# A change to a kernel

A Trainium2 kernel in raw Bass. Each change is traced through the code before it is run; then its result is given, and at the end why.

## The inputs

From the reference program:

~~~python
kernel_name = 'mk_perceiver_d1_seqx_r4_d4aa80'
~~~

The reference program's inputs, by name, type and shape:

~~~text
x: float32 [8, 64, 256]
ctx_1024: float32 [8, 1601, 256]
L0_xattn_Wq: float32 [256, 256]
L0_xattn_bq: float32 [256]
L0_xattn_Wk: float32 [256, 256]
L0_xattn_bk: float32 [256]
L0_xattn_Wv: float32 [256, 256]
L0_xattn_bv: float32 [256]
L0_xattn_Wo: float32 [256, 256]
L0_xattn_bo: float32 [256]
L0_xattn_g0: float32 [256]
L0_xattn_b0: float32 [256]
L0_xattn_g1: float32 [256]
L0_xattn_b1: float32 [256]
L0_attn_w_q: float32 [16, 256]
L0_attn_b_q: float32 [16]
L0_attn_w_k: float32 [16, 256]
L0_attn_b_k: float32 [16]
L0_ffn_W1: float32 [8, 256, 1024]
L0_ffn_b1: float32 [8, 1024]
L0_ffn_W2: float32 [8, 1024, 256]
L0_ffn_b2: float32 [8, 256]
L0_ffn_Wr: float32 [256, 8]
L0_ffn_br: float32 [8]
~~~

## The kernel

This version passes the check below. Parts that the changes do not touch are left out, as marked.

~~~python
from contextlib import ExitStack
import concourse.bass as bass
from concourse import mybir
F32 = mybir.dt.float32
BF16 = mybir.dt.bfloat16
ALU = mybir.AluOpType
ACT = mybir.ActivationFunctionType
AX = mybir.AxisListType
ET = mybir.EngineType
EPS = 1e-5
def perceiver_kernel(nc, x, ctx_in, Wq, bq, Wk, bk, Wv, bv, Wo, bo, g0, b0, g1, b1,
                     w_q, b_q, w_k, b_k, W1, fb1, W2, fb2, Wr, br, out):
    NB, SQ, D = x.shape
    SK = ctx_in.shape[1]
    H, DH = 16, D // 16
    P = 128
    KD = D // P
    NT = NB * SQ // P
    T = NB * SQ
    KT = -(-SK // P)
    KL = SK - (KT - 1) * P
    CH = 4
    NC = -(-KT // CH)
    HG = H // 2
    NPJ = HG // 2
    FC = NC - 1
    UG = NPJ * FC + 1
    UB = 2 * UG
    NV = -(-KT // 2)
    NTR = KD * NC
    NKP = 2 * NC
    QR = 6 * DH
    KR = QR + 3
    VW = DH + 1
    RP = 4
    assert KT == FC * CH + 1 and NPJ * P <= 512
    RR = 4
    E_, F_ = W1.shape[0], W1.shape[2]
    FT = F_ // P
    QD = w_q.shape[0]
    def width(c):
        return min(CH * P, SK - c * CH * P)
    def keys(t):
        return min(P, SK - t * P)
    def unit(u):
        if u < UG - 1:
            j, c = divmod(u, FC)
            return [(j, c * CH + t, t) for t in range(CH)]
        return [(j, KT - 1, j) for j in range(NPJ)]
    def ring_free(n, b, first):
        if n >= RP:
            return b * UB + n - RP + 1
        if first:
            return None
        return (b - 1) * UB + max(m for m in range(UB) if m % RP == n) + 1
    ctx = ExitStack()
    with ctx:
        def sb(name, shape, dt=F32):
            return ctx.enter_context(nc.sbuf_tensor(name, shape, dt))
        def sem(name):
            return ctx.enter_context(nc.semaphore(name))
        bank = [ctx.enter_context(nc.psum_tensor(f"bank{n}", [P, 512], F32)) for n in range(8)]
        bkT = [bank[0], bank[1]]
        bkV = [bank[2], bank[1]]
        bkX = [bank[3], bank[4]]
        bkS = [bank[5], bank[6]]
        bkK = [bank[5], bank[6], bank[3], bank[4]]
        bkO = bank[7]
        q_scr = nc.dram_tensor("q_parts", [3, D, T], BF16, kind="Internal").ap()
        k_scr = nc.dram_tensor("k_parts", [3, D, SK], BF16, kind="Internal").ap()
        ident = sb("ident", [P, P])
        identb = sb("identb", [P, P], BF16)
        wq_sb = sb("wq_sb", [P, KD, D])
        wk_sb = sb("wk_sb", [P, KD, D])
        wv_sb = sb("wv_sb", [P, KD, D])
        wo_sb = sb("wo_sb", [P, KD, D])
        wkv = sb("wkv", [P, KD, D])
# ... lines 78 to 82 left out
        x_sb = sb("x_sb", [P, NT, D])
        xn = sb("xn", [P, NT, D])
        xnT = sb("xnT", [P, KD, T])
        qtok = sb("qtok", [P, NT, D])
        st = sb("st", [P, NT, 6])
# ... lines 88 to 95 left out
        bqk = sb("bqk", [QD, 2])
        wr_sb = sb("wr_sb", [P, KD, E_])
        br_row = sb("br_row", [P, E_])
        b1_rows = sb("b1_rows", [E_ * FT, P])
        b1c = sb("b1c", [P, E_ * FT])
        b2_sb = sb("b2_sb", [E_, D])
        iota8 = sb("iota8", [P, E_])
        attn = ExitStack()
        def ab(name, shape, dt=F32):
            return attn.enter_context(nc.sbuf_tensor(name, shape, dt))
        cx = ab("cx", [P, KT, D])
        cxT = ab("cxT", [P, KD, SK])
        kp = [ab(f"kp{n}", [P, KD, SK], BF16) for n in range(3)]
# ... lines 109 to 115 left out
        def setup_sb(name, shape, dt=F32):
            return setup.enter_context(nc.sbuf_tensor(name, shape, dt))
# ... lines 118 to 132 left out
        s4 = sb("s4", [P, NT])
        r4 = sb("r4", [P, NT])
        pblk = sb("pblk", [P, NT, P])
        pT = sb("pT", [P, NT, P])
        lg = sb("lg", [P, NT, E_])
        ex = sb("ex", [P, NT, E_])
        gates = sb("gates", [P, NT, E_])
        gT = sb("gT", [E_, T])
        acc = sb("acc", [P, NT, D])
        w1_sb = [sb(f"w1_sb{n}", [P, KD, F_]) for n in range(2)]
        w2_sb = [sb(f"w2_sb{n}", [P, FT, D]) for n in range(2)]
        hT = sb("hT", [P, FT, T])
        s_const = sem("s_const")
        s_ones = sem("s_ones")
        s_kones = sem("s_kones")
        l_x = sem("l_x")
        l_wk = sem("l_wk")
        l_w = sem("l_w")
# ... lines 151 to 198 left out
        s_iota = sem("s_iota")
# ... lines 200 to 219 left out
        s_att = sem("s_att")
        s_xn3 = sem("s_xn3")
        s_lg = sem("s_lg")
        s_lsub = sem("s_lsub")
        s_lexp = sem("s_lexp")
        s_gate = sem("s_gate")
        s_gT = sem("s_gT")
        s_gTc = sem("s_gTc")
        s_b2 = sem("s_b2")
        l_w1 = [sem(f"l_w1_{n}") for n in range(2)]
        l_w2 = [sem(f"l_w2_{n}") for n in range(2)]
        s_h = sem("s_h")
        s_hT = sem("s_hT")
        s_y = sem("s_y")
        s_acc = sem("s_acc")
        l_out = sem("l_out")
        chain = [0]
        norms = [0]
        def link(dve, ins):
            chain[0] += 1
            ins.then_inc(s_chain, 1)
            dve.wait_ge(s_chain, chain[0])
        def layernorm(dve, dst, src, done=None):
            for t in range(NT):
                ins = dve.bn_stats(st[:, t, :], src[:, t, :])
            link(dve, ins)
            for t in range(NT):
                ins = dve.bn_aggr(mv[:, t, :], st[:, t, :])
            link(dve, ins)
            norms[0] += 1
            dve.tensor_scalar(ve[:, :], mv[:, :, 1], EPS, None, ALU.add).then_inc(s_var, 1)
            dve.wait_ge(s_pow, norms[0])
            link(dve, dve.scalar_tensor_tensor(out=nwt[:, :], in0=rstd[:, :], scalar=-0.5, in1=rstd[:, :],
                                               op0=ALU.mult, op1=ALU.mult))
            link(dve, dve.tensor_tensor(nwt[:, :], nwt[:, :], ve[:, :], ALU.mult))
            link(dve, dve.scalar_tensor_tensor(out=rstd[:, :], in0=nwt[:, :], scalar=1.5, in1=rstd[:, :],
                                               op0=ALU.add, op1=ALU.mult))
            for t in range(NT):
                ins = dve.tensor_scalar(dst[:, t, :], src[:, t, :], mv[:, t, 0:1], rstd[:, t:t + 1],
                                        ALU.subtract, ALU.mult)
                if done is not None:
                    ins.then_inc(done, 1)
            if done is None:
                link(dve, ins)
        def row(n):
            return rows[:, n:n + 1, :].broadcast_to([P, NT, D])
        def pool_pow(pool, n):
            pool.wait_ge(s_var, n)
            pool.tensor_tensor(rstd[:, :], ve[:, :], half[:, :], ALU.pow).then_inc(s_pow, 1)
        def tail_loads(sp):
            for e in range(E_):
                if e >= 2:
                    sp.wait_ge(s_h, FT * (e - 1))
                sp.dma_start(w1_sb[e % 2][:, :, :], W1[e].rearrange("(k p) f -> p k f", p=P)
                             ).then_inc(l_w1[e % 2], 16)
                if e >= 2:
                    sp.wait_ge(s_y, FT * (e - 1))
                sp.dma_start(w2_sb[e % 2][:, :, :], W2[e].rearrange("(f p) d -> p f d", p=P)
                             ).then_inc(l_w2[e % 2], 16)
            sp.wait_ge(s_acc, E_ + 1)
            sp.dma_start(out.rearrange("b s d -> (b s) d").rearrange("(t p) d -> p t d", p=P), acc[:, :, :]
                         ).then_inc(l_out, 16)
            sp.wait_ge(l_out, 16)
        def tail_pool(pool):
            pool.wait_ge(s_qb, NB)
            pool.memset(pblk[:, :, :], 0.0).then_inc(s_pz, 1)
            for e in range(E_):
                pool.memset(iota8[:, e:e + 1], float(e)).then_inc(s_iota, 1)
            pool_pow(pool, 2)
            pool_pow(pool, 3)
            pool_pow(pool, 4)
            pool.wait_ge(s_scc, 1)
            for hb in range(2):
                r = hb * SQ
                pool.affine_select(out=sc[r:r + SQ, :, :], in_=sc[r:r + SQ, :, :], compare_op=ALU.is_ge,
                                   fill=-10000.0, base=0, pattern=[[0, NT], [-1, SQ]],
                                   channel_multiplier=1).then_inc(s_mask, 1)
                pool.wait_ge(s_mask, hb + 1)
            pool_pow(pool, 5)
        def evac_T(act, done):
            for k in range(KD):
                act.wait_ge(s_nT, done + k + 1)
                act.activation(xnT[:, k, :], bank[k][:, :], ACT.Copy).then_inc(s_nTc, 1)
        def tail_act(act):
            act.wait_ge(s_smallT, 1)
            act.activation(wqkT[:, :, :, :].rearrange("p a k q -> p (a k q)"), bank[2][:, 0:2 * KD * QD], ACT.Copy
                           ).then_inc(s_smallc, 1)
            act.activation(b1c[:, :], bank[2][:, P:P + E_ * FT], ACT.Copy).then_inc(s_smallc, 1)
            evac_T(act, 0)
            for n in range(2):
                act.wait_ge(s_wob, n + 1)
                act.activation(o_sb[:, 2 * n:2 * n + 2, :], o_sb[:, 2 * n:2 * n + 2, :], ACT.Gelu
                               ).then_inc(s_gelu, 1)
            evac_T(act, 2)
            act.wait_ge(s_qk, 1)
            act.activation(q2T[:, :], bank[4][0:QD, :], ACT.Identity, bias=bqk[:, 0:1]).then_inc(s_qkc, 1)
            act.wait_ge(s_qk, 2)
            act.activation(k2T[:, :], bank[5][0:QD, :], ACT.Identity, bias=bqk[:, 1:2]).then_inc(s_qkc, 1)
            act.wait_ge(s_sc, 1)
            act.activation(sc[:, :, :].rearrange("p t k -> p (t k)"), bank[6][:, 0:NT * SQ], ACT.Copy,
# ... lines 320 to 323 left out
            act.activation(pT[:, :, :].rearrange("p t k -> p (t k)"), bank[7][:, :], ACT.Copy).then_inc(s_pTc, 1)
            evac_T(act, 4)
            act.wait_ge(s_lsub, 1)
            act.activation(ex[:, :, :], lg[:, :, :], ACT.Exp).then_inc(s_lexp, 1)
            act.wait_ge(s_gT, 1)
            act.activation(gT[:, :], bank[4][0:E_, :], ACT.Copy).then_inc(s_gTc, 1)
            for n in range(E_ * FT):
                act.wait_ge(s_h, n + 1)
                if n >= FT:
                    act.wait_ge(s_y, n - FT + 1)
                act.activation(hT[:, n % FT, :], bank[n % 4][:, :], ACT.Gelu, bias=b1c[:, n:n + 1]
                               ).then_inc(s_hT, 1)
        def transpose_x(pe, ready, at):
            pe.wait_ge(ready, at)
            for k in range(KD):
                for t in range(NT):
                    mm = pe.transpose(bank[k][:, t * P:(t + 1) * P], xn[:, t, k * P:(k + 1) * P], ident[:, :])
                mm.then_inc(s_nT, 1)
        def tail_pe(pe):
            pe.wait_ge(l_small, 16 * 8)
            for a in range(2):
                for k in range(KD):
                    pe.transpose(bank[2][:, (a * KD + k) * QD:(a * KD + k + 1) * QD],
                                 wqk[:, a, k * P:(k + 1) * P], ident[0:QD, 0:QD])
            pe.transpose(bank[2][:, P:P + E_ * FT], b1_rows[:, :], ident[0:E_ * FT, 0:E_ * FT]
                         ).then_inc(s_smallT, 1)
            transpose_x(pe, s_o1, 1)
# ... lines 351 to 374 left out
            for t in range(NT):
                mm = pe.transpose(bank[7][:, t * P:(t + 1) * P], pblk[:, t, :], ident[:, :])
            mm.then_inc(s_pT, 1)
            pe.wait_ge(s_pTc, 1)
            for t in range(NT):
                mm = pe.matmul(bank[2 + t // 2][:, (t % 2) * D:(t % 2 + 1) * D], pT[:, t, :], xn[:, t, :],
                               start=True, stop=True)
                if t % 2:
                    mm.then_inc(s_att, 1)
            transpose_x(pe, s_xn3, NT)
            pe.wait_ge(s_nTc, 6)
            for t in range(NT):
                for k in range(KD):
                    mm = pe.matmul(bank[5][:, t * E_:(t + 1) * E_], xnT[:, k, t * P:(t + 1) * P], wr_sb[:, k, :],
                                   start=(t == 0 and k == 0), stop=(k == KD - 1), skip_group_check=True)
            mm.then_inc(s_lg, 1)
            pe.wait_ge(s_gate, 1)
            for t in range(NT):
                mm = pe.transpose(bank[4][0:E_, t * P:(t + 1) * P], gates[:, t, :], ident[:, :])
            mm.then_inc(s_gT, 1)
            pe.wait_ge(s_gTc, 1)
            for t in range(NT):
                mm = pe.matmul(bank[6 + t // 2][:, (t % 2) * D:(t % 2 + 1) * D], gT[:, t * P:(t + 1) * P], b2_sb[:, :],
                               start=True, stop=True)
            mm.then_inc(s_b2, 1)
            for n in range(E_ * FT + 1):
                if n < E_ * FT:
                    e, f = divmod(n, FT)
                    if f == 0:
                        pe.wait_ge(l_w1[e % 2], 16 * (e // 2 + 1))
                    if n >= 4:
                        pe.wait_ge(s_hT, n - 3)
                    for k in range(KD):
                        mm = pe.matmul(bank[n % 4][:, :], w1_sb[e % 2][:, k, f * P:(f + 1) * P], xnT[:, k, :],
                                       start=(k == 0), stop=(k == KD - 1))
                    mm.then_inc(s_h, 1)
                if n:
                    e, f = divmod(n - 1, FT)
                    if f == 0:
                        pe.wait_ge(l_w2[e % 2], 16 * (e // 2 + 1))
                        pe.wait_ge(s_acc, e)
                    pe.wait_ge(s_hT, n)
                    for t in range(NT):
                        mm = pe.matmul(bank[4 + 2 * (e % 2) + t // 2][:, (t % 2) * D:(t % 2 + 1) * D],
                                       hT[:, f, t * P:(t + 1) * P], w2_sb[e % 2][:, f, :],
                                       start=(f == 0 and t % 2 == 0), stop=(f == FT - 1), skip_group_check=True)
                    mm.then_inc(s_y, 1)
        def tail_dve(dve):
            dve.wait_ge(l_xa, 32)
            link(dve, dve.tensor_tensor(o_sb[:, :, :], o_sb[:, :, :], qtok[:, :, :], ALU.add))
            layernorm(dve, xn, o_sb)
            link(dve, dve.tensor_tensor(xn[:, :, :], xn[:, :, :], row(3), ALU.mult))
            dve.tensor_tensor(xn[:, :, :], xn[:, :, :], row(4), ALU.add).then_inc(s_o1, 1)
            for n in range(2):
                dve.wait_ge(s_wo, n + 1)
                dve.tensor_tensor(o_sb[:, 2 * n:2 * n + 2, :], bank[2 + n][:, :].rearrange("p (t d) -> p t d", t=2),
                                  rows[:, 2:3, :].broadcast_to([P, 2, D]), ALU.add).then_inc(s_wob, 1)
            dve.wait_ge(s_gelu, 2)
            dve.wait_ge(s_o1, 1)
            link(dve, dve.tensor_tensor(o_sb[:, :, :], o_sb[:, :, :], xn[:, :, :], ALU.add))
            layernorm(dve, xn, o_sb)
            link(dve, dve.tensor_tensor(xn[:, :, :], xn[:, :, :], row(5), ALU.mult))
            link(dve, dve.tensor_tensor(xn[:, :, :], xn[:, :, :], row(6), ALU.add))
            link(dve, dve.tensor_tensor(x_sb[:, :, :], x_sb[:, :, :], xn[:, :, :], ALU.add))
# ... lines 439 to 447 left out
            for half in range(2):
                r = slice(half * SQ, (half + 1) * SQ)
                ins = dve.tensor_tensor(pblk[r, :, r], sc[r, :, :],
                                        r4[r, :].unsqueeze(2).broadcast_to([SQ, NT, SQ]), ALU.mult)
            ins.then_inc(s_pblk, 1)
            dve.wait_ge(s_xn2, NT)
            for n in range(2):
                dve.wait_ge(s_att, n + 1)
                ins = dve.tensor_tensor(x_sb[:, 2 * n:2 * n + 2, :], bank[2 + n][:, :].rearrange(
                    "p (t d) -> p t d", t=2), x_sb[:, 2 * n:2 * n + 2, :], ALU.add)
            link(dve, ins)
            layernorm(dve, xn, x_sb, s_xn3)
            dve.wait_ge(s_lg, 1)
            dve.wait_ge(s_iota, E_)
            link(dve, dve.tensor_tensor(lg[:, :, :], bank[5][:, 0:NT * E_].rearrange("p (t e) -> p t e", e=E_),
                                        br_row[:, :].unsqueeze(1).broadcast_to([P, NT, E_]), ALU.add))
            link(dve, dve.tensor_reduce(s4[:, :], lg[:, :, :], AX.X, ALU.max))
            wide = [P, NT, E_]
            dve.tensor_tensor(lg[:, :, :], lg[:, :, :], s4[:, :].unsqueeze(2).broadcast_to(wide),
                              ALU.subtract).then_inc(s_lsub, 1)
            dve.wait_ge(s_lsub, 1)
            link(dve, dve.tensor_scalar(gates[:, :, :], lg[:, :, :], 0.0, -float(E_), ALU.is_ge, ALU.mult))
            link(dve, dve.tensor_tensor(gates[:, :, :], gates[:, :, :],
                                        iota8[:, :].unsqueeze(1).broadcast_to(wide), ALU.add))
            link(dve, dve.tensor_reduce(s4[:, :], gates[:, :, :], AX.X, ALU.min))
            link(dve, dve.tensor_tensor(gates[:, :, :], gates[:, :, :],
                                        s4[:, :].unsqueeze(2).broadcast_to(wide), ALU.is_equal))
            dve.wait_ge(s_lexp, 1)
            link(dve, dve.tensor_reduce(s4[:, :], ex[:, :, :], AX.X, ALU.add))
            link(dve, dve.reciprocal(r4[:, :], s4[:, :]))
            dve.tensor_tensor(gates[:, :, :], gates[:, :, :], r4[:, :].unsqueeze(2).broadcast_to(wide),
                              ALU.mult).then_inc(s_gate, 1)
            dve.wait_ge(s_b2, 1)
            for n in range(2):
                ins = dve.tensor_tensor(acc[:, 2 * n:2 * n + 2, :], bank[6 + n][:, :].rearrange(
                    "p (t d) -> p t d", t=2), x_sb[:, 2 * n:2 * n + 2, :], ALU.add)
            ins.then_inc(s_acc, 1)
            for e in range(E_):
                dve.wait_ge(s_y, FT * (e + 1))
                dve.wait_ge(s_acc, e + 1)
                for t in range(NT):
                    ins = dve.scalar_tensor_tensor(
                        out=acc[:, t, :], in0=bank[4 + 2 * (e % 2) + t // 2][:, (t % 2) * D:(t % 2 + 1) * D],
                        scalar=gates[:, t, e:e + 1], in1=acc[:, t, :], op0=ALU.mult, op1=ALU.add)
                ins.then_inc(s_acc, 1)
        block = ctx.enter_context(nc.Block())
        def proj_order():
            order = []
            for c in range(NC):
                order += [("t", c * KD + kt) for kt in range(KD)]
                if c:
                    order.append(("k", c - 1))
            return order + [("k", NC - 1)] + [("k", NC + c) for c in range(NC)]
        def value_order():
            order, w = [("v", 0), ("o", 0)], 0
            for t in range(1, KT):
                order.append(("v", t))
                while w < min(UG, (UG * t + KT - 5) // (KT - 4)):
                    order.append(("b", w))
                    w += 1
                if t == KT - 3:
                    order.append(("p", 0))
            return order + [("m", 0)]
# ... lines 511 to 523 left out
        def batch_order(first):
            return ([] if first else proj_order() + score_order(1, False)) + value_order() + score_order(0, True)
        TAIL_ORDER = score_order(1, False) + [("o", 0)]
        def over_batches(eng_type, body):
            body(0, True)
            with nc.Fori(1, NB, engines=(eng_type,)) as i:
                body(i, False)
        @block.sync
        def _(sp):
            sp.dma_start(wk_sb[:, :, :], Wk.rearrange("(k p) n -> p k n", p=P)).then_inc(l_wk, 16)
            sp.dma_start(bkc[:, :], bk.rearrange("(k p) -> p k", p=P), allow_slow_non_contiguous=True).then_inc(l_wk, 16)
            sp.dma_start(x_sb[:, :, :], x.rearrange("b s d -> (b s) d").rearrange("(t p) d -> p t d", p=P)
                         ).then_inc(l_x, 16)
            for dst, src in ((wq_sb, Wq), (wv_sb, Wv), (wo_sb, Wo)):
                sp.dma_start(dst[:, :, :], src.rearrange("(k p) n -> p k n", p=P)).then_inc(l_w, 16)
            sp.dma_start(bqc[:, :], bq.rearrange("(k p) -> p k", p=P), allow_slow_non_contiguous=True).then_inc(l_w, 16)
            for n, vec in enumerate((bq, bv, bo, g0, b0, g1, b1)):
                sp.dma_start(rows[:, n, :], vec.rearrange("(a n) -> a n", a=1).broadcast_to([P, D])
                             ).then_inc(l_rows, 16)
            sp.dma_start(wqk[:, 0, :], w_q).then_inc(l_small, 16)
            sp.dma_start(wqk[:, 1, :], w_k).then_inc(l_small, 16)
            sp.dma_start(bqk[:, 0:1], b_q.rearrange("(p a) -> p a", a=1), allow_slow_non_contiguous=True).then_inc(l_small, 16)
            sp.dma_start(bqk[:, 1:2], b_k.rearrange("(p a) -> p a", a=1), allow_slow_non_contiguous=True).then_inc(l_small, 16)
            sp.dma_start(wr_sb[:, :, :], Wr.rearrange("(k p) e -> p k e", p=P)).then_inc(l_small, 16)
            sp.dma_start(br_row[:, :], br.rearrange("(a n) -> a n", a=1).broadcast_to([P, E_])).then_inc(l_small, 16)
            sp.dma_start(b1_rows[:, :], fb1.rearrange("e (f p) -> (e f) p", p=P)).then_inc(l_small, 16)
            sp.dma_start(b2_sb[:, :], fb2).then_inc(l_small, 16)
            def write_keys(i, g, first):
                if g:
                    sp.wait_ge(s_k3, i * NKP + 2 * NC)
                if not first:
                    sp.wait_ge(l_kst[g], i * 96)
                if not g:
                    sp.wait_ge(s_k3, i * NKP + NC)
                for n in range(3):
                    sp.dma_start(k_scr[n, g * P:(g + 1) * P, :], kp[n][:, g, :]).then_inc(l_kw[g], 16)
            def stack_keys(i, g, first):
                if not first:
                    sp.wait_ge(s_pv, i * UB - (1 - g) * UG)
                sp.wait_ge(l_kw[g], i * 48 + 48)
                for slot, part in enumerate((0, 0, 0, 1, 1, 2)):
                    sp.dma_start(kst[slot * DH:(slot + 1) * DH, g * HG:(g + 1) * HG, :],
                                 k_scr[part, g * P:(g + 1) * P, :].rearrange("(h d) n -> d h n", d=DH)
                                 ).then_inc(l_kst[g], 16)
# ... lines 568 to 588 left out
        def _(pool):
            pool.memset(half[:, :], -0.5).then_inc(s_half, 1)
            pool.memset(ident[:, :], 0.0).then_inc(s_const, 1)
            pool.memset(identb[:, :], 0.0).then_inc(s_const, 1)
            pool.wait_ge(s_const, 2)
            for m in (ident, identb):
                pool.affine_select(out=m[:, :], in_=m[:, :], compare_op=ALU.not_equal, fill=1.0, base=0,
                                   pattern=[[-1, P]], channel_multiplier=1).then_inc(s_const, 1)
            pool.wait_ge(s_half, 1)
            pool_pow(pool, 1)
# ... lines 599 to 601 left out
            def body(i, first):
# ... lines 603 to 616 left out
                pool.wait_ge(s_k3, i * NKP + NKP)
                pool.tensor_copy(qb[0:QR, :, :], qst[:, :, bass.ds(i * SQ, SQ)]).then_inc(s_qb, 1)
                if first:
                    pool.wait_ge(s_qb, 1)
# ... lines 621 to 625 left out
        def _(act):
            def load_ctx(b, c):
                full = min(CH, (SK - c * CH * P) // P)
                if full:
                    rows_ = ctx_in[bass.ds(b, 1), c * CH * P:(c * CH + full) * P, :]
                    act.dma_start(cx[:, c * CH:c * CH + full, :],
                                 rows_.rearrange("a (t p) d -> p (a t) d", p=P)).then_inc(l_ctx[c], 16)
                else:
                    act.dma_start(cx[0:KL, KT - 1:KT, :],
                                 ctx_in[bass.ds(b, 1), (KT - 1) * P:SK, :].rearrange("a p d -> p a d")
                                 ).then_inc(l_ctx[c], 16)
            for c in range(NC):
                load_ctx(0, c)
            def body(i, first, order, more):
                for kind, n in order:
                    if kind == "t":
# ... lines 642 to 652 left out
                    elif kind == "k":
# ... lines 654 to 658 left out
                        act.activation(kp[0][:, g, c * CH * P:c * CH * P + w], bkK[n % 4][:, 0:w],
                                       ACT.Identity, bias=bkc[:, g:g + 1]).then_inc(s_k1, 1)
                    elif kind == "m":
                        act.wait_ge(s_mtr, 2 * i + n + 1)
# ... lines 663 to 691 left out
            for n in range(2):
                act.wait_ge(s_xtr, n + 1)
                act.activation(xnT[:, n, :], bank[n][:, :], ACT.Copy).then_inc(s_xT, 1)
            for n in range(2):
                act.wait_ge(s_wtr, n + 1)
# ... lines 697 to 888 left out
        def _(dve):
            dve.wait_ge(l_x, 16)
            layernorm(dve, xn, x_sb, s_xn)
            def body(i, first, order):
                for kind, n in order:
# ... lines 894 to 900 left out
                    elif kind == "k":
# ... lines 902 to 907 left out
                        dve.scalar_tensor_tensor(out=res[:, n % RR, 0:w], in0=bkK[n % 4][:, 0:w],
                                                 scalar=bkc[:, g:g + 1], in1=kp[0][:, g, at],
                                                 op0=ALU.add, op1=ALU.subtract).then_inc(s_res, 1)
                        dve.wait_ge(s_res, i * NKP + n + 1)
                        if c == 0 and not first:
                            dve.wait_ge(l_kw[g], i * 48)
                        dve.tensor_copy(kp[1][:, g, at], res[:, n % RR, 0:w]).then_inc(s_k2, 1)
                    elif kind == "b":
# ... lines 916 to 921 left out
                        else:
                            dve.tensor_reduce(mx[:, g * NPJ:(g + 1) * NPJ, FC],
                                              bkX[n % 2][:, 0:NPJ * KL].rearrange("p (j k) -> p j k", j=NPJ),
                                              AX.X, ALU.max).then_inc(s_mx, 1)
                    elif kind == "p":
                        dve.wait_ge(s_mx, i * UB + (n + 1) * UG)
# ... lines 928 to 958 left out
            dve.wait_ge(l_w, 64)
            dve.tensor_scalar(bqs[:, :], bqc[:, :], DH ** -0.5, None, ALU.mult).then_inc(s_bqs, 1)
            dve.wait_ge(s_qf, 2)
            link(dve, dve.tensor_copy(qp[0][:, :, :], qf[:, :, :]))
# ... lines 963 to 966 left out
            dve.wait_ge(s_qtp, 3)
            dve.tensor_tensor(bkv[:, :], bank[7][:, 0:D], rows[:, 1, :], ALU.add).then_inc(s_qt, 1)
            for n in range(2):
                ins = dve.tensor_tensor(qtok[:, 2 * n:2 * n + 2, :],
                                        bank[n][:, :].rearrange("p (t d) -> p t d", t=2),
                                        rows[:, 0:1, :].broadcast_to([P, 2, D]), ALU.add)
                ins.then_inc(s_qt, 1)
            dve.wait_ge(s_qt, 3)
            link(dve, dve.tensor_tensor(qtok[:, :, :], qtok[:, :, :],
# ... lines 976 to 980 left out
_INS = ["x", "ctx_1024", "L0_xattn_Wq", "L0_xattn_bq", "L0_xattn_Wk", "L0_xattn_bk", "L0_xattn_Wv", "L0_xattn_bv",
# ... lines 982 to 984 left out
def kernel(**inputs):
# ... lines 986 to 991 left out
    for name in _INS:
        a = _np.ascontiguousarray(inputs[name])
        arrays[f"in_{name}"] = a
        args.append(nc.dram_tensor(f"in_{name}", a.shape, _mybir.dt.from_np(a.dtype), kind="ExternalInput").ap())
    shape = inputs["x"].shape
    args.append(nc.dram_tensor("out_0", shape, _mybir.dt.float32, kind="ExternalOutput").ap())
# ... lines 998 to 1001 left out
~~~

## The check

Each version is built for the chip and then run in the instruction-level simulator with its race detector on. The run must end, and the outputs must be finite and agree with the reference within bounds. A version can fail by a data race, a semaphore race, a deadlock, NaN or inf, wrong values, a read of memory that it has not written, or a refusal by the build. The simulator fills memory that was never written with NaN and refuses most reads of bytes that still belong to an earlier tile.

## Change 1, to the kernel above

~~~diff
--- before.py
+++ after.py
@@ -38,6 +38,8 @@
     E_, F_ = W1.shape[0], W1.shape[2]
     FT = F_ // P
     QD = w_q.shape[0]
+    NS = NT + E_ - 1
+    assert NS % 2 == 1
     def width(c):
         return min(CH * P, SK - c * CH * P)
     def keys(t):
@@ -68,6 +70,8 @@
         bkO = bank[7]
         q_scr = nc.dram_tensor("q_parts", [3, D, T], BF16, kind="Internal").ap()
         k_scr = nc.dram_tensor("k_parts", [3, D, SK], BF16, kind="Internal").ap()
+        x_scr = nc.dram_tensor("x_slots", [NS * P, D], F32, kind="Internal").ap()
+        y_scr = nc.dram_tensor("y_slots", [NS * P, D], F32, kind="Internal").ap()
         ident = sb("ident", [P, P])
         identb = sb("identb", [P, P], BF16)
         wq_sb = sb("wq_sb", [P, KD, D])
@@ -99,7 +103,8 @@
         b1_rows = sb("b1_rows", [E_ * FT, P])
         b1c = sb("b1c", [P, E_ * FT])
         b2_sb = sb("b2_sb", [E_, D])
-        iota8 = sb("iota8", [P, E_])
+        iota = sb("iota", [P, NS])
+        iota8 = iota[:, 0:E_]
         attn = ExitStack()
         def ab(name, shape, dt=F32):
             return attn.enter_context(nc.sbuf_tensor(name, shape, dt))
@@ -139,9 +144,29 @@
         gates = sb("gates", [P, NT, E_])
         gT = sb("gT", [E_, T])
         acc = sb("acc", [P, NT, D])
+        before = sb("before", [P, P])
+        all1 = sb("all1", [P, P])
+        lower = sb("lower", [P, E_, E_])
+        chosen = sb("chosen", [P, NT, E_])
+        earlier = sb("earlier", [P, NT + 1, E_])
+        ntiles = sb("ntiles", [P, E_])
+        scan = sb("scan", [P, E_, E_])
+        base = sb("base", [P, E_])
+        rank = sb("rank", [P, NT, E_])
+        slot_f = sb("slot_f", [P, NT])
+        slot = sb("slot", [P, NT], mybir.dt.uint32)
+        past = sb("past", [P, NS, E_])
+        expert_f = sb("expert_f", [P, NS])
+        expert = sb("expert", [P, NS], mybir.dt.int32)
+        zero = sb("zero", [P, D])
         w1_sb = [sb(f"w1_sb{n}", [P, KD, F_]) for n in range(2)]
         w2_sb = [sb(f"w2_sb{n}", [P, FT, D]) for n in range(2)]
-        hT = sb("hT", [P, FT, T])
+        xg = sb("xg", [P, NS, D])
+        xgT = sb("xgT", [P, KD, P])
+        h_sb = sb("h_sb", [P, F_])
+        hT = sb("hT", [P, FT, P])
+        y_sb = sb("y_sb", [P, NS, D])
+        yg = sb("yg", [P, NT, D])
         s_const = sem("s_const")
         s_ones = sem("s_ones")
         s_kones = sem("s_kones")
@@ -228,9 +253,25 @@
         s_b2 = sem("s_b2")
         l_w1 = [sem(f"l_w1_{n}") for n in range(2)]
         l_w2 = [sem(f"l_w2_{n}") for n in range(2)]
+        s_zero = sem("s_zero")
+        s_route = sem("s_route")
+        l_zero = sem("l_zero")
+        s_chosen = sem("s_chosen")
+        s_rank = sem("s_rank")
+        s_slot = sem("s_slot")
+        s_expert = sem("s_expert")
+        l_slots = sem("l_slots")
+        l_xg = [sem(f"l_xg{n}") for n in range(2)]
+        s_xg = sem("s_xg")
+        s_xgT = sem("s_xgT")
         s_h = sem("s_h")
-        s_hT = sem("s_hT")
+        s_hc = sem("s_hc")
+        s_ht = sem("s_ht")
+        s_gelu2 = sem("s_gelu2")
         s_y = sem("s_y")
+        s_yc = sem("s_yc")
+        l_y = sem("l_y")
+        l_yg = sem("l_yg")
         s_acc = sem("s_acc")
         l_out = sem("l_out")
         chain = [0]
@@ -266,25 +307,65 @@
         def pool_pow(pool, n):
             pool.wait_ge(s_var, n)
             pool.tensor_tensor(rstd[:, :], ve[:, :], half[:, :], ALU.pow).then_inc(s_pow, 1)
+        def over_tiles(eng_type, step):
+            step(0, 0, True)
+            with nc.Fori(0, (NS - 3) // 2, engines=(eng_type,)) as i:
+                step(2 * i + 1, 1, True)
+                step(2 * i + 2, 0, True)
+            step(NS - 2, 1, False)
+            step(NS - 1, 0, False)
         def tail_loads(sp):
-            for e in range(E_):
-                if e >= 2:
-                    sp.wait_ge(s_h, FT * (e - 1))
-                sp.dma_start(w1_sb[e % 2][:, :, :], W1[e].rearrange("(k p) f -> p k f", p=P)
-                             ).then_inc(l_w1[e % 2], 16)
-                if e >= 2:
-                    sp.wait_ge(s_y, FT * (e - 1))
-                sp.dma_start(w2_sb[e % 2][:, :, :], W2[e].rearrange("(f p) d -> p f d", p=P)
-                             ).then_inc(l_w2[e % 2], 16)
-            sp.wait_ge(s_acc, E_ + 1)
+            sp.wait_ge(s_zero, 1)
+            sp.dma_start(x_scr.rearrange("(s p) d -> p s d", p=P), zero[:, :].unsqueeze(1).broadcast_to([P, NS, D])
+                         ).then_inc(l_zero, 16)
+            def load_w1(e, ring):
+                sp.dma_start(w1_sb[ring][:, :, :], W1[e].rearrange("a (k p) f -> p (a k) f", p=P)
+                             ).then_inc(l_w1[ring], 16)
+            def load_w2(e, ring):
+                sp.dma_start(w2_sb[ring][:, :, :], W2[e].rearrange("a (f p) d -> p (a f) d", p=P)
+                             ).then_inc(l_w2[ring], 16)
+            def expert_of(tile):
+                return bass.ds(sp.value_load(expert[0:1, bass.ds(tile, 1)], min_val=0, max_val=E_ - 1), 1)
+            load_w1(slice(0, 1), 0)
+            load_w2(slice(0, 1), 0)
+            sp.wait_ge(s_expert, 1)
+            e = expert_of(1)
+            sp.wait_ge(l_slots, NT * 16)
+            slots = x_scr.rearrange("(s p) d -> p s d", p=P)
+            sp.dma_start(xg[:, 0:2, :], slots[:, 0:2, :]).then_inc(l_xg[0], 16)
+            load_w1(e, 1)
+            load_w2(e, 1)
+            sp.dma_start(xg[:, 2:NS, :], slots[:, 2:NS, :]).then_inc(l_xg[1], 16)
+            def step(s, ring, more):
+                if more:
+                    e = expert_of(s + 2)
+                    sp.wait_ge(s_h, 2 * s + 2)
+                    load_w1(e, ring)
+                sp.wait_ge(s_y, s + 1)
+                if more:
+                    load_w2(e, ring)
+                sp.wait_ge(s_yc, s + 1)
+                sp.dma_start(y_scr[bass.ds(s * P, P), :], y_sb[:, bass.ds(s, 1), :].rearrange("p a d -> p (a d)")
+                             ).then_inc(l_y, 16)
+            over_tiles(ET.SP, step)
+            sp.wait_ge(s_acc, 2)
             sp.dma_start(out.rearrange("b s d -> (b s) d").rearrange("(t p) d -> p t d", p=P), acc[:, :, :]
                          ).then_inc(l_out, 16)
             sp.wait_ge(l_out, 16)
         def tail_pool(pool):
             pool.wait_ge(s_qb, NB)
             pool.memset(pblk[:, :, :], 0.0).then_inc(s_pz, 1)
-            for e in range(E_):
-                pool.memset(iota8[:, e:e + 1], float(e)).then_inc(s_iota, 1)
+            pool.memset(zero[:, :], 0.0).then_inc(s_zero, 1)
+            for n in range(NS):
+                pool.memset(iota[:, n:n + 1], float(n)).then_inc(s_iota, 1)
+            pool.memset(all1[:, :], 1.0).then_inc(s_route, 1)
+            pool.memset(before[:, :], 1.0).then_inc(s_route, 1)
+            pool.memset(lower[:, :, :], 1.0).then_inc(s_route, 1)
+            pool.wait_ge(s_route, 3)
+            pool.affine_select(out=before[:, :], in_=before[:, :], compare_op=ALU.is_gt, fill=0.0, base=0,
+                               pattern=[[1, P]], channel_multiplier=-1).then_inc(s_route, 1)
+            pool.affine_select(out=lower[:, :, :], in_=lower[:, :, :], compare_op=ALU.is_gt, fill=0.0, base=0,
+                               pattern=[[1, E_], [-1, E_]], channel_multiplier=0).then_inc(s_route, 1)
             pool_pow(pool, 2)
             pool_pow(pool, 3)
             pool_pow(pool, 4)
@@ -296,6 +377,16 @@
                                    channel_multiplier=1).then_inc(s_mask, 1)
                 pool.wait_ge(s_mask, hb + 1)
             pool_pow(pool, 5)
+            pool.wait_ge(l_zero, 16)
+            pool.wait_ge(s_xn3, NT)
+            pool.wait_ge(s_slot, 1)
+            for t in range(NT):
+                pool.indirect_dma_start(x_scr[:, :], bass.IndirectOffsetOnAxis(ap=slot[:, t:t + 1], axis=0),
+                                        xn[:, t, :], None).then_inc(l_slots, 16)
+            pool.wait_ge(l_y, NS * 16)
+            for t in range(NT):
+                pool.indirect_dma_start(yg[:, t, :], None, y_scr[:, :],
+                                        bass.IndirectOffsetOnAxis(ap=slot[:, t:t + 1], axis=0)).then_inc(l_yg, 16)
         def evac_T(act, done):
             for k in range(KD):
                 act.wait_ge(s_nT, done + k + 1)
@@ -327,12 +418,14 @@
             act.activation(ex[:, :, :], lg[:, :, :], ACT.Exp).then_inc(s_lexp, 1)
             act.wait_ge(s_gT, 1)
             act.activation(gT[:, :], bank[4][0:E_, :], ACT.Copy).then_inc(s_gTc, 1)
-            for n in range(E_ * FT):
-                act.wait_ge(s_h, n + 1)
-                if n >= FT:
-                    act.wait_ge(s_y, n - FT + 1)
-                act.activation(hT[:, n % FT, :], bank[n % 4][:, :], ACT.Gelu, bias=b1c[:, n:n + 1]
-                               ).then_inc(s_hT, 1)
+            act.wait_ge(s_expert, 1)
+            def step(s, ring, more):
+                e = act.value_load(expert[0:1, bass.ds(s, 1)], min_val=0, max_val=E_ - 1)
+                for f in range(FT):
+                    act.wait_ge(s_ht, s * FT + f + 1)
+                    act.activation(hT[:, f, :], bank[2 + f // 4][:, f % 4 * P:(f % 4 + 1) * P], ACT.Gelu,
+                                   bias=b1c[:, bass.ds(e * FT + f, 1)]).then_inc(s_gelu2, 1)
+            over_tiles(ET.Activation, step)
         def transpose_x(pe, ready, at):
             pe.wait_ge(ready, at)
             for k in range(KD):
@@ -388,37 +481,66 @@
                     mm = pe.matmul(bank[5][:, t * E_:(t + 1) * E_], xnT[:, k, t * P:(t + 1) * P], wr_sb[:, k, :],
                                    start=(t == 0 and k == 0), stop=(k == KD - 1), skip_group_check=True)
             mm.then_inc(s_lg, 1)
+            pe.wait_ge(s_route, 5)
+            pe.wait_ge(s_chosen, 1)
+            pe.matmul(bank[6][:, 0:NT * E_], before[:, :], chosen[:, :, :].rearrange("p t e -> p (t e)"),
+                      start=True, stop=False, skip_group_check=True)
+            pe.matmul(bank[6][:, 0:NT * E_], all1[:, :], earlier[:, 0:NT, :].rearrange("p t e -> p (t e)"),
+                      start=False, stop=True, skip_group_check=True)
+            pe.matmul(bank[7][:, 0:E_], all1[:, :], earlier[:, NT, :], start=True, stop=True).then_inc(s_rank, 1)
             pe.wait_ge(s_gate, 1)
             for t in range(NT):
                 mm = pe.transpose(bank[4][0:E_, t * P:(t + 1) * P], gates[:, t, :], ident[:, :])
             mm.then_inc(s_gT, 1)
             pe.wait_ge(s_gTc, 1)
             for t in range(NT):
-                mm = pe.matmul(bank[6 + t // 2][:, (t % 2) * D:(t % 2 + 1) * D], gT[:, t * P:(t + 1) * P], b2_sb[:, :],
+                mm = pe.matmul(bank[2 + t // 2][:, (t % 2) * D:(t % 2 + 1) * D], gT[:, t * P:(t + 1) * P], b2_sb[:, :],
                                start=True, stop=True)
             mm.then_inc(s_b2, 1)
-            for n in range(E_ * FT + 1):
-                if n < E_ * FT:
-                    e, f = divmod(n, FT)
-                    if f == 0:
-                        pe.wait_ge(l_w1[e % 2], 16 * (e // 2 + 1))
-                    if n >= 4:
-                        pe.wait_ge(s_hT, n - 3)
+            def tokens(s):
+                for k in range(KD):
+                    mm = pe.transpose(bank[4][:, k * P:(k + 1) * P],
+                                      xg[:, bass.ds(s, 1), k * P:(k + 1) * P].rearrange("p a d -> p (a d)"),
+                                      ident[:, :])
+                mm.then_inc(s_xg, 1)
+            def hidden(s, ring):
+                pe.wait_ge(l_w1[ring], 8 * (s - ring) + 16)
+                pe.wait_ge(s_xgT, s + 1)
+                for n in range(2):
                     for k in range(KD):
-                        mm = pe.matmul(bank[n % 4][:, :], w1_sb[e % 2][:, k, f * P:(f + 1) * P], xnT[:, k, :],
+                        mm = pe.matmul(bank[n][:, :], xgT[:, k, :], w1_sb[ring][:, k, n * 512:(n + 1) * 512],
                                        start=(k == 0), stop=(k == KD - 1))
                     mm.then_inc(s_h, 1)
-                if n:
-                    e, f = divmod(n - 1, FT)
-                    if f == 0:
-                        pe.wait_ge(l_w2[e % 2], 16 * (e // 2 + 1))
-                        pe.wait_ge(s_acc, e)
-                    pe.wait_ge(s_hT, n)
-                    for t in range(NT):
-                        mm = pe.matmul(bank[4 + 2 * (e % 2) + t // 2][:, (t % 2) * D:(t % 2 + 1) * D],
-                                       hT[:, f, t * P:(t + 1) * P], w2_sb[e % 2][:, f, :],
-                                       start=(f == 0 and t % 2 == 0), stop=(f == FT - 1), skip_group_check=True)
-                    mm.then_inc(s_y, 1)
+            def turn(s):
+                for f in range(FT):
+                    if f % 4 == 0:
+                        pe.wait_ge(s_hc, 2 * s + f // 4 + 1)
+                    pe.transpose(bank[2 + f // 4][:, f % 4 * P:(f % 4 + 1) * P], h_sb[:, f * P:(f + 1) * P],
+                                 ident[:, :]).then_inc(s_ht, 1)
+            def result(s, ring):
+                pe.wait_ge(l_w2[ring], 8 * (s - ring) + 16)
+                for f in range(FT):
+                    pe.wait_ge(s_gelu2, s * FT + f + 1)
+                    mm = pe.matmul(bank[5][:, 0:D], hT[:, f, :], w2_sb[ring][:, f, :],
+                                   start=(f == 0), stop=(f == FT - 1))
+                mm.then_inc(s_y, 1)
+            pe.wait_ge(s_acc, 1)
+            pe.wait_ge(l_xg[0], 16)
+            tokens(0)
+            hidden(0, 0)
+            def step(s, ring, more):
+                if isinstance(s, int) and s == 1 or not isinstance(s, int):
+                    pe.wait_ge(l_xg[1], 16)
+                last = isinstance(s, int) and s == NS - 1
+                if not last:
+                    tokens(s + 1)
+                turn(s)
+                if not last:
+                    hidden(s + 1, 1 - ring)
+                if not (isinstance(s, int) and s == 0):
+                    pe.wait_ge(s_yc, s)
+                result(s, ring)
+            over_tiles(ET.PE, step)
         def tail_dve(dve):
             dve.wait_ge(l_xa, 32)
             link(dve, dve.tensor_tensor(o_sb[:, :, :], o_sb[:, :, :], qtok[:, :, :], ALU.add))
@@ -458,7 +580,7 @@
             link(dve, ins)
             layernorm(dve, xn, x_sb, s_xn3)
             dve.wait_ge(s_lg, 1)
-            dve.wait_ge(s_iota, E_)
+            dve.wait_ge(s_iota, NS)
             link(dve, dve.tensor_tensor(lg[:, :, :], bank[5][:, 0:NT * E_].rearrange("p (t e) -> p t e", e=E_),
                                         br_row[:, :].unsqueeze(1).broadcast_to([P, NT, E_]), ALU.add))
             link(dve, dve.tensor_reduce(s4[:, :], lg[:, :, :], AX.X, ALU.max))
@@ -470,26 +592,68 @@
             link(dve, dve.tensor_tensor(gates[:, :, :], gates[:, :, :],
                                         iota8[:, :].unsqueeze(1).broadcast_to(wide), ALU.add))
             link(dve, dve.tensor_reduce(s4[:, :], gates[:, :, :], AX.X, ALU.min))
-            link(dve, dve.tensor_tensor(gates[:, :, :], gates[:, :, :],
+            link(dve, dve.tensor_tensor(chosen[:, :, :], gates[:, :, :],
                                         s4[:, :].unsqueeze(2).broadcast_to(wide), ALU.is_equal))
+            link(dve, dve.memset(earlier[:, 0, :], 0.0))
+            for t in range(NT):
+                ins = dve.tensor_tensor(earlier[:, t + 1, :], earlier[:, t, :], chosen[:, t, :], ALU.add)
+                if t < NT - 1:
+                    link(dve, ins)
+            ins.then_inc(s_chosen, 1)
             dve.wait_ge(s_lexp, 1)
             link(dve, dve.tensor_reduce(s4[:, :], ex[:, :, :], AX.X, ALU.add))
             link(dve, dve.reciprocal(r4[:, :], s4[:, :]))
-            dve.tensor_tensor(gates[:, :, :], gates[:, :, :], r4[:, :].unsqueeze(2).broadcast_to(wide),
+            dve.tensor_tensor(gates[:, :, :], chosen[:, :, :], r4[:, :].unsqueeze(2).broadcast_to(wide),
                               ALU.mult).then_inc(s_gate, 1)
+            dve.wait_ge(s_rank, 1)
+            dve.wait_ge(s_route, 5)
+            count = bank[7][:, 0:E_]
+            link(dve, dve.tensor_scalar(ntiles[:, :], count, float(P), 1.0, ALU.is_gt, ALU.add))
+            for n in range(2, NT):
+                link(dve, dve.scalar_tensor_tensor(out=ntiles[:, :], in0=count, scalar=float(n * P),
+                                                   in1=ntiles[:, :], op0=ALU.is_gt, op1=ALU.add))
+            link(dve, dve.tensor_tensor(scan[:, :, :], lower[:, :, :],
+                                        ntiles[:, :].unsqueeze(1).broadcast_to([P, E_, E_]), ALU.mult))
+            link(dve, dve.tensor_reduce(base[:, :], scan[:, :, :], AX.X, ALU.add))
+            link(dve, dve.scalar_tensor_tensor(
+                out=rank[:, :, :], in0=base[:, :].unsqueeze(1).broadcast_to(wide), scalar=float(P),
+                in1=bank[6][:, 0:NT * E_].rearrange("p (t e) -> p t e", e=E_), op0=ALU.mult, op1=ALU.add))
+            link(dve, dve.tensor_tensor(rank[:, :, :], rank[:, :, :], chosen[:, :, :], ALU.mult))
+            link(dve, dve.tensor_reduce(slot_f[:, :], rank[:, :, :], AX.X, ALU.add))
+            dve.tensor_copy(slot[:, :], slot_f[:, :]).then_inc(s_slot, 1)
+            link(dve, dve.tensor_tensor(ntiles[:, :], ntiles[:, :], base[:, :], ALU.add))
+            link(dve, dve.tensor_tensor(past[:, :, :], iota[:, :].unsqueeze(2).broadcast_to([P, NS, E_]),
+                                        ntiles[:, :].unsqueeze(1).broadcast_to([P, NS, E_]), ALU.is_ge))
+            link(dve, dve.tensor_reduce(expert_f[:, :], past[:, :, :], AX.X, ALU.add))
+            dve.tensor_scalar(expert[:, :], expert_f[:, :], float(E_ - 1), None, ALU.min).then_inc(s_expert, 1)
             dve.wait_ge(s_b2, 1)
             for n in range(2):
-                ins = dve.tensor_tensor(acc[:, 2 * n:2 * n + 2, :], bank[6 + n][:, :].rearrange(
+                ins = dve.tensor_tensor(acc[:, 2 * n:2 * n + 2, :], bank[2 + n][:, :].rearrange(
                     "p (t d) -> p t d", t=2), x_sb[:, 2 * n:2 * n + 2, :], ALU.add)
             ins.then_inc(s_acc, 1)
-            for e in range(E_):
-                dve.wait_ge(s_y, FT * (e + 1))
-                dve.wait_ge(s_acc, e + 1)
-                for t in range(NT):
-                    ins = dve.scalar_tensor_tensor(
-                        out=acc[:, t, :], in0=bank[4 + 2 * (e % 2) + t // 2][:, (t % 2) * D:(t % 2 + 1) * D],
-                        scalar=gates[:, t, e:e + 1], in1=acc[:, t, :], op0=ALU.mult, op1=ALU.add)
-                ins.then_inc(s_acc, 1)
+            def tokens(s):
+                dve.wait_ge(s_xg, s + 1)
+                dve.tensor_copy(xgT[:, :, :].rearrange("p k t -> p (k t)"), bank[4][:, 0:D]).then_inc(s_xgT, 1)
+            def hidden(s):
+                for n in range(2):
+                    dve.wait_ge(s_h, 2 * s + n + 1)
+                    dve.tensor_copy(h_sb[:, n * 512:(n + 1) * 512], bank[n][:, :]).then_inc(s_hc, 1)
+            tokens(0)
+            hidden(0)
+            def step(s, ring, more):
+                if not (isinstance(s, int) and s == NS - 1):
+                    tokens(s + 1)
+                    hidden(s + 1)
+                dve.wait_ge(s_y, s + 1)
+                dve.tensor_copy(y_sb[:, bass.ds(s, 1), :].rearrange("p a d -> p (a d)"), bank[5][:, 0:D]
+                                ).then_inc(s_yc, 1)
+            over_tiles(ET.DVE, step)
+            dve.wait_ge(s_acc, 1)
+            dve.wait_ge(l_yg, NT * 16)
+            for t in range(NT):
+                ins = dve.scalar_tensor_tensor(out=acc[:, t, :], in0=yg[:, t, :], scalar=r4[:, t:t + 1],
+                                               in1=acc[:, t, :], op0=ALU.mult, op1=ALU.add)
+            ins.then_inc(s_acc, 1)
         block = ctx.enter_context(nc.Block())
         def proj_order():
             order = []
~~~

### Trace

1. Hunks in order.
- `NS = NT + E_ - 1`, with an oddness assert.
- DRAM scratch `x_scr` and `y_scr`, each [NS*128, D].
- `iota8` becomes a view of `iota` [P, NS].
- New SBUF: `before, all1, lower, chosen, earlier, ntiles, scan, base, rank, slot_f, slot, past, expert_f, expert, zero, xg, xgT, h_sb, y_sb, yg`. `hT` shrinks.
- New semaphores `s_zero` to `l_yg`; `s_hT` goes.
- `tail_loads`: zero fill, expert-indexed weight loads, slot loads, y stores.
- `tail_pool`: constants, scatter, gather.
- `tail_act`: Gelu reads banks 2 and 3.
- `tail_pe`: rank matmuls in banks 6 and 7, b2 in 2 and 3, tokens in bank 4, hidden in 0 and 1, turned tiles in 2 and 3, result in 5.
- `tail_dve`: routing, evacuations, final add.

2. Shapes. `(t % 2) * D` pairs per bank, `n * 512` twice and `pblk` halves fit D=256, KD=2, F_=1024, FT=8, NT=4. E_=8 is suggested by the name `iota8`. Then NS=11, which is odd. The tile count is the sum of max(1, ceil(c/128)) over 8 experts with 512 tokens. The extreme is one expert with 505 tokens (4 tiles) and seven with one tile, giving 11. This fits NS.

3. Routing values. `before` keeps 1 where q - p > 0, so the matmul gives row q the count of chosen tokens at p < q. `all1` times `earlier[:, 0:NT]` adds the earlier token tiles. `earlier[:, NT]` is the total. `lower` keeps 1 where the first index exceeds the second, so `base` sums the tiles of earlier experts. `ntiles` is 1 + (c>128) + (c>256) + (c>384). `expert` counts ends <= slot tile, capped at 7. Tile 0 belongs to expert 0, matching `load_w1(slice(0, 1), 0)`. `chosen` is one-hot, so slots are unique, as the Trainium skill's DMA page requires of a scatter. The final add multiplies by `r4`, and b2 enters through `gates`. The values close.

4. Rank banks. Bank 7 was read by ACT for `pT`, closed for PE by `pe.wait_ge(s_pTc, 1)`. Bank 6 was the score bank, whose ACT read precedes `pT`. The last att reads of banks 2 and 3 precede `s_xn3`, which PE waits on before the b2 matmuls. These close.

5. Weight ring. `hidden(0,0)` waits for `l_w1[0]` >= 16, `hidden(1,1)` for `l_w1[1]` >= 16, `hidden(2,0)` for 32, `hidden(10,0)` for 96. The loads on ring 0 are tiles 0, 2, 4, 6, 8, 10, which is 96. SP reloads the ring of tile s after `sp.wait_ge(s_h, 2 * s + 2)`, and the W2 ring after `s_y` s+1. `Fori(0, 4)` gives s=1..8, then come 9 and 10 with `more` False. The last load is tile 10, issued at s=8. Counts close.

6. Waiting cycle? PE at s: tokens(s+1), turn(s) needing `s_hc` 2s+2, hidden(s+1), then `s_yc` >= s. DVE at s-1 has already done tokens(s) and hidden(s) and then increments `s_yc` to s, needing `s_y` s, which PE supplied in result(s-1). For s=0, 5 and 10 the chain advances. No deadlock in the printed parts.

7. DRAM order. The zero fill ends with `l_zero` 16, waited by Pool before the scatter. SP waits `l_slots` 64, the full count of four DMAs. The gather waits `l_y` 176, all 11 stores. Each row of `x_scr` and `y_scr` is written before it is read. `tokens(1)` reads `xg[:, 1]`, inside the first load; tokens(2) follows the wait on `l_xg[1]`. These close.

8. Reused SBUF. `xgT` for s+1 is written after `s_xg` s+2; PE issues that transpose after hidden(s), and the skill's TensorE page says matmuls complete in program order. `h_sb` for s+1 is written after `s_h` from hidden(s+1), which follows turn(s). `hT` for s is written after turn(s), which follows result(s-1). All close.

9. Banks 0, 1, 4 and 5. hidden(s+1) writes 0 and 1 after turn(s) waited for both `s_hc` copies. Bank 4 is rewritten only after hidden(s) waited for `s_xgT`. Bank 5 is rewritten after `pe.wait_ge(s_yc, s)`. These close by bank.

10. Banks 2 and 3: does ACT read a bank while PE still writes it? PE runs `pe.transpose(bank[2 + f // 4][:, f % 4 * P:(f % 4 + 1) * P], ...).then_inc(s_ht, 1)` for f=0..7, with a wait only at f=0 and f=4, and that wait is on `s_hc`, a DVE copy. ACT waits `act.wait_ge(s_ht, s * FT + f + 1)` and reads `bank[2 + f // 4]`.
- s=0, f=0: `s_ht`=1 releases ACT onto bank 2 columns 0:128. PE moves at once to f=1, bank 2 columns 128:256, then f=2 and f=3. No wait of PE on `s_gelu2` lies between.
- s=5, f=4: `s_ht`=45 releases ACT onto bank 3 columns 0:128 while PE writes columns 128:512 of bank 3.
- s=10: the same, with `s_ht` 81 to 84 for bank 2.
The bytes differ, but the bank and all four quadrants are the same. The skill's PSUM page states that a TensorE write and a ScalarE read in one bank and quadrant collide even at disjoint columns. It asks for ordering by bank. The printed uses around it signal PE completion once per bank (`s_nT`, `s_att`, `s_h`); here the signal comes per quarter bank. The question stays open: nothing orders these accesses.

11. Across tiles the same banks are safe, since result(s) waits `s_gelu2` up to 8s+8 before turn(s+1). The fault is inside one turn.

12. Early Pool writes. After `pool.wait_ge(s_qb, NB)` Pool now also fills `zero`, `all1`, `before` and `lower`. That wait follows `s_k3` of the last batch, while `value_order` work of that batch comes after `proj_order`. `iota` sits before `attn`, but the four new constants are allocated after the `attn` and `setup` stacks. If those stacks were closed first, they lie on attention buffers. `s4` to `acc` take 16+16+2048+2048+384+2048+4096 = 10656 bytes before `before`, less than `cx` with KT 13 (13312 bytes), but with tail buffers that are left out `cxT` or a later buffer could be hit. The closing lines and other tail buffers are left out; this is a possible second race, not counted as shown.

13. Operand legality. GpSimd touches only SBUF and DRAM. DVE reads one PSUM input in the `rank` and `ntiles` instructions. `slot` is uint32 and `expert` int32 in SBUF. Matmul outputs are at most 512 columns. SBUF growth is about 23 KiB and the total cannot be formed. No refusal is seen.

14. Weighing. Routing, counts and DRAM ordering hold. The unordered pair of step 10 occurs on every tile, starting with tile 0: PE writes bank 2 at f=1 with nothing holding it behind ACT's read at f=0. The possible overlay of step 12 would be met earlier and is the same kind of fault. The forecast is a data race in the form of a PSUM bank conflict. The remaining doubt is whether the detector judges by bank or by bytes.

Verdict before the run: it fails with a data race (chance of passing: 32 in 100).

### Result

The version was refused by the build.

~~~text
AssertionError: a register-held lhsT / LDWEIGHTS address is not supported with float32 operands
  line 543, in tail_pe: over_tiles(ET.PE, step)
  line 313, in over_tiles: step(2 * i + 1, 1, True)
  line 536, in step: tokens(s + 1)
  line 502, in tokens: mm = pe.transpose(bank[4][:, k * P:(k + 1) * P],
~~~

## Trying a fix

The message says that a float32 stationary operand may not sit at a register-held address. `transpose` computes `in.T @ identity`, so its data is the stationary side. `tokens` takes it from `xg[:, bass.ds(s, 1), ...]`. With `s` 0 the offset is constant; in `step(2 * i + 1, 1, True)`, `tokens(s + 1)` makes it depend on the loop register. The line that slices `xg` this way, added by the change, set it off.

A repair that keeps the float32 transpose on PE must supply a fixed address. DVE can copy the tile into one buffer, since it already waits for `s_xg` before the next copy; the other printed PE operands in the loop are static. Step 10's separate bank overlap is also closed, by holding ACT until all four transposes of a bank are complete.

~~~diff
--- before.py
+++ after.py
@@ -163,4 +163,5 @@
         w2_sb = [sb(f"w2_sb{n}", [P, FT, D]) for n in range(2)]
         xg = sb("xg", [P, NS, D])
+        xc = sb("xc", [P, D])
         xgT = sb("xgT", [P, KD, P])
         h_sb = sb("h_sb", [P, F_])
@@ -264,4 +265,5 @@
         l_xg = [sem(f"l_xg{n}") for n in range(2)]
         s_xg = sem("s_xg")
+        s_xc = sem("s_xc")
         s_xgT = sem("s_xgT")
         s_h = sem("s_h")
@@ -423,5 +425,5 @@
                 e = act.value_load(expert[0:1, bass.ds(s, 1)], min_val=0, max_val=E_ - 1)
                 for f in range(FT):
-                    act.wait_ge(s_ht, s * FT + f + 1)
+                    act.wait_ge(s_ht, s * FT + f // 4 * 4 + 4)
                     act.activation(hT[:, f, :], bank[2 + f // 4][:, f % 4 * P:(f % 4 + 1) * P], ACT.Gelu,
                                    bias=b1c[:, bass.ds(e * FT + f, 1)]).then_inc(s_gelu2, 1)
@@ -499,8 +501,7 @@
             mm.then_inc(s_b2, 1)
             def tokens(s):
+                pe.wait_ge(s_xc, s + 1)
                 for k in range(KD):
-                    mm = pe.transpose(bank[4][:, k * P:(k + 1) * P],
-                                      xg[:, bass.ds(s, 1), k * P:(k + 1) * P].rearrange("p a d -> p (a d)"),
-                                      ident[:, :])
+                    mm = pe.transpose(bank[4][:, k * P:(k + 1) * P], xc[:, k * P:(k + 1) * P], ident[:, :])
                 mm.then_inc(s_xg, 1)
             def hidden(s, ring):
@@ -526,10 +527,7 @@
                 mm.then_inc(s_y, 1)
             pe.wait_ge(s_acc, 1)
-            pe.wait_ge(l_xg[0], 16)
             tokens(0)
             hidden(0, 0)
             def step(s, ring, more):
-                if isinstance(s, int) and s == 1 or not isinstance(s, int):
-                    pe.wait_ge(l_xg[1], 16)
                 last = isinstance(s, int) and s == NS - 1
                 if not last:
@@ -633,4 +631,5 @@
             ins.then_inc(s_acc, 1)
             def tokens(s):
+                dve.tensor_copy(xc[:, :], xg[:, bass.ds(s, 1), :].rearrange("p a d -> p (a d)")).then_inc(s_xc, 1)
                 dve.wait_ge(s_xg, s + 1)
                 dve.tensor_copy(xgT[:, :, :].rearrange("p k t -> p (k t)"), bank[4][:, 0:D]).then_inc(s_xgT, 1)
@@ -639,7 +638,10 @@
                     dve.wait_ge(s_h, 2 * s + n + 1)
                     dve.tensor_copy(h_sb[:, n * 512:(n + 1) * 512], bank[n][:, :]).then_inc(s_hc, 1)
+            dve.wait_ge(l_xg[0], 16)
             tokens(0)
             hidden(0)
             def step(s, ring, more):
+                if not (isinstance(s, int) and s == 0):
+                    dve.wait_ge(l_xg[1], 16)
                 if not (isinstance(s, int) and s == NS - 1):
                     tokens(s + 1)
~~~

The transposes now read `xc` at a constant address. `s_xc` orders each copy before them, and the earlier wait on `s_xg` orders the next copy after them; DVE takes over both `l_xg` waits. No cycle arises, as `result(s - 1)` precedes `tokens(s + 1)` on PE. One semaphore and 1 KiB per partition are added. The overlay doubted in step 12, or another refusal the build had not reached, may still show, so passing is only somewhat likelier than not. Chance of passing: 57 in 100.

The patched version read memory that it had not written, or went out of bounds.

~~~text
RuntimeError: Attempt to read data for sbuf tensor cxT (id: 39) accessed memory that's potentially conflicting with
  - before (line 61, 
~~~

### A second try, on top of the first

The first fault is gone: the build no longer refuses the version, and the overlay that step 12 doubted now shows. The message, cut after "line 61,", says that a read of `cxT` met bytes belonging to `before`. `cxT` comes from the `attn` stack; `before` is allocated later, likely after that stack is closed. `tail_pool` fills `before` behind `s_qb` alone, which follows `s_k3`, while value work likely still reads `cxT`.

The memset lines added by the change set it off; `all1`, `lower` and `zero` share the slip. They need an order after attention. `pool_pow(pool, 2)` supplies it: its `s_var` comes from the layernorm that follows `l_xa` at 32, likely the loaded attention result. Moving that one call ahead covers all four buffers.

~~~diff
--- before.py
+++ after.py
@@ -358,4 +358,5 @@
             pool.wait_ge(s_qb, NB)
             pool.memset(pblk[:, :, :], 0.0).then_inc(s_pz, 1)
+            pool_pow(pool, 2)
             pool.memset(zero[:, :], 0.0).then_inc(s_zero, 1)
             for n in range(NS):
@@ -369,5 +370,4 @@
             pool.affine_select(out=lower[:, :, :], in_=lower[:, :, :], compare_op=ALU.is_gt, fill=0.0, base=0,
                                pattern=[[1, E_], [-1, E_]], channel_multiplier=0).then_inc(s_route, 1)
-            pool_pow(pool, 2)
             pool_pow(pool, 3)
             pool_pow(pool, 4)
~~~

Pool now fills `zero`, `iota`, `all1`, `before` and `lower` only after DVE has begun the tail. SP waits for `s_zero`, so its tail loads also follow attention. The `pool_pow` calls keep their order 2 to 5, and DVE needs `s_iota` and PE `s_route` only later, so no cycle arises. The remaining risk is the routed loop, which has not been seen to run: a race or a refused dynamic access there may still show. Chance of passing: 70 in 100.

The patched version passed the check.

The run confirms that `before` no longer meets reads of `cxT`, and the loop with `xc` passes; nothing was run on a chip. The patch cures both faults for the check. It gives up the early fills, `iota` among them, which lies ahead of `attn` and needed no delay; allocating the four buffers there, if there is room, would keep them early. No run tested the `s_ht` edit alone. The message named `before` alone; that `all1`, `lower` and `zero` also lay over attention buffers is inferred. What `l_xa` loads and where the `attn` stack closes were guessed, since those lines are left out.

## Why change 1 failed

The first rule is the builder's, taken from its message. Before the change the expert loop was unrolled in Python, so every PE address in it was a constant.

The second rule is that a buffer laid over an earlier one may be written only after the last uses of the earlier one. Before the change, `iota8` lay ahead of `attn`, and `pblk` was the only later buffer that `tail_pool` filled straight after `s_qb`. By step 12's sum, which leaves out unprinted buffers, it ends within `cx`.

On a chip. The build refuses this version, so no program exists and nothing reaches a chip.

The trace in hindsight. Step 13 failed. It checked DVE inputs, GpSimd memory, integer dtypes and matmul width, then wrote "No refusal is seen" without taking up the one PE operand indexed by `bass.ds(s, 1)`. Step 5 had run the `Fori` trips, so it was known that `s` becomes a register value. The `dt=F32` default was printed too.

Step 12 was right in its suspicion: its size sum alone leaves `before` inside `cx`, but it allowed for the left-out buffers, and the second run met the overlay. It left this as "a possible second race, not counted as shown", and the check reported it as a conflicting read of `cxT`.

Step 14 forecast a data race from step 10, where the build refused the version first. Step 10's PE write against ACT read in one bank was never put to a run: the first try closed it before any version was built through. By the PSUM rule that step 10 cites, it stands as a fault of its own, and the patched version holds ACT back until the bank is complete.

To carry over. When a PE sequence moves from an unrolled loop into `nc.Fori`, check each float32 stationary operand, the data input of a transpose included, for an address held in a register, whether it comes from the loop counter or from a loaded value. When new buffers follow a closed stack, check that their first writes wait for the last uses of the buffers beneath them.
